# A change to a kernel

A Trainium2 kernel in raw Bass. Each change is traced through the code before it is run; then its result is given, and at the end why.

## The inputs

From the reference program:

~~~python
kernel_name = 'mk_seq_postln_d1_jaxref_r4_9dc92a'
_drawn_inputs = setup_inputs
def setup_inputs(seed: int=0):
    np.random.seed(seed)
    _w = jnp.asarray
    def _L0_attn_setup():
        import jax, jax.numpy as jnp
        import numpy as np
        D_MODEL = 256
        D_STATE = 64
        EXPAND = 2
        D_INNER = D_MODEL * EXPAND
        DT_RANK = 32
        B, L = (4, 1024)
        key = jax.random.key(seed)
        ks = jax.random.split(key, 8)
        s = lambda fan_in: 1.0 / np.sqrt(fan_in)
        return {'x': jax.random.normal(ks[0], (B, L, D_MODEL), dtype=jnp.float32), 'W_in': jax.random.uniform(ks[1], (2 * D_INNER, D_MODEL), minval=-s(D_MODEL), maxval=s(D_MODEL)), 'conv_w': jax.random.uniform(ks[2], (D_INNER, 1, 4), minval=-s(4), maxval=s(4)), 'conv_b': jax.random.uniform(ks[3], (D_INNER,), minval=-s(4), maxval=s(4)), 'W_x': jax.random.uniform(ks[4], (DT_RANK + 2 * D_STATE, D_INNER), minval=-s(D_INNER), maxval=s(D_INNER)), 'W_dt': jax.random.uniform(ks[5], (D_INNER, DT_RANK), minval=-s(DT_RANK), maxval=s(DT_RANK)), 'b_dt': jax.random.uniform(ks[6], (D_INNER,), minval=-s(DT_RANK), maxval=s(DT_RANK)), 'W_out': jax.random.uniform(ks[7], (D_MODEL, D_INNER), minval=-s(D_INNER), maxval=s(D_INNER))}
    _L0_attn_in = _L0_attn_setup()
    def _L0_ffn_setup():
        import jax, jax.numpy as jnp
        import numpy as np
        E = 16
        K = 4
        NG = 4
        TG = 2
        SCALE = 2.5
        NORM_TOPK = True
        H = 256
        I = 128
        SH_I = I * 2
        B, S = (2, 512)
        key = jax.random.key(seed)
        ks = jax.random.split(key, 9)
        def w(k, shape, fan_in):
            return jax.random.normal(k, shape, jnp.float32) * (1.0 / np.sqrt(fan_in))
        return {'hidden_states': jax.random.normal(ks[0], (B, S, H), jnp.float32), 'gate_w': w(ks[1], (E, H), H), 'gate_bias': jnp.zeros((E,), jnp.float32), 'Wg': w(ks[2], (E, I, H), H), 'Wu': w(ks[3], (E, I, H), H), 'Wd': w(ks[4], (E, H, I), I), 'Ws_g': w(ks[5], (SH_I, H), H), 'Ws_u': w(ks[6], (SH_I, H), H), 'Ws_d': w(ks[7], (H, SH_I), SH_I)}
    _L0_ffn_in = _L0_ffn_setup()
    _d = {'L0_attn_x': _L0_attn_in['x'], 'L0_attn_W_in': _L0_attn_in['W_in'], 'L0_attn_conv_w': _L0_attn_in['conv_w'], 'L0_attn_conv_b': _L0_attn_in['conv_b'], 'L0_attn_W_x': _L0_attn_in['W_x'], 'L0_attn_W_dt': _L0_attn_in['W_dt'], 'L0_attn_b_dt': _L0_attn_in['b_dt'], 'L0_attn_W_out': _L0_attn_in['W_out'], 'L0_ffn_gate_w': _L0_ffn_in['gate_w'], 'L0_ffn_gate_bias': _L0_ffn_in['gate_bias'], 'L0_ffn_Wg': _L0_ffn_in['Wg'], 'L0_ffn_Wu': _L0_ffn_in['Wu'], 'L0_ffn_Wd': _L0_ffn_in['Wd'], 'L0_ffn_Ws_g': _L0_ffn_in['Ws_g'], 'L0_ffn_Ws_u': _L0_ffn_in['Ws_u'], 'L0_ffn_Ws_d': _L0_ffn_in['Ws_d']}
    _x0 = _d['L0_attn_x']
    _d['L0_attn_x'] = jax.random.normal(jax.random.fold_in(jax.random.key(seed), 1), (2, 2048, 256), dtype=_x0.dtype)
    del _x0
    return _d
def setup_inputs(seed=0):
    import zlib
    import numpy as np
    out = dict(_drawn_inputs(seed))
    spreads = {'L0_ffn_gate_bias': (0.0, 0.1)}
    factors = {'L0_attn_W_x': 6.592, 'L0_attn_W_dt': 6.322, 'L0_attn_b_dt': 5.03}
    for name, (base, spread) in spreads.items():
        noise = np.random.default_rng([zlib.crc32(name.encode()), seed]).standard_normal(out[name].shape)
        drawn = base * np.exp(spread * noise) if base else spread * noise
        out[name] = jnp.asarray(drawn.astype(out[name].dtype))
    for name, factor in factors.items():
        out[name] = (out[name] * factor).astype(out[name].dtype)
    return out
~~~

## The kernel

This version passes the check below. Parts that the changes do not touch are left out, as marked.

~~~python
import concourse.bass as bass
from concourse import mybir
from contextlib import ExitStack
P = 128
F32 = mybir.dt.float32
F32R = mybir.dt.float32r
BF16 = mybir.dt.bfloat16
I32 = mybir.dt.int32
ALU = mybir.AluOpType
ACT = mybir.ActivationFunctionType
AX_X = mybir.AxisListType.X
EPS = 1e-5
SCALE = 2.5
TOP = 4
# ... lines 15 to 18 left out
EXP_MAX = 2.0 ** 60
def mamba_moe(nc, x_tok, x_T, w_in_T, conv_w, conv_b, w_x_T, w_dt_T, b_dt, w_out_T,
              gate_w_T, gate_bias, wg_T, wu_T, wd_T, ws_g_T, ws_u_T, ws_d_T, out, seq_len):
    N, D = x_tok.shape
    DI = w_in_T.shape[1] // 2
    R = w_dt_T.shape[0]
    TAPS = conv_w.shape[2]
    E, _, I = wg_T.shape
    SH = ws_d_T.shape[0]
    T = 512
    NT = N // T
    SUB = T // P
    KD, KI, KS = D // P, DI // P, SH // P
    NG = 4
    EG = E // NG
    ROW = D + 2 * E
# ... lines 35 to 40 left out
    HTILES = -(-(N // HALVES * TOP // P + E) // (SUB * RING)) * SUB * RING
    NTILES = HALVES * HTILES
    HALO = TAPS - 1
    x_buf = nc.dram_tensor("x_buf", (HALVES * HALF, ROW), F32).ap()
    y_buf = nc.dram_tensor("y_buf", (TOP * N, D), F32).ap()
    with ExitStack() as ctx:
# ... lines 47 to 50 left out
        psum = ctx.enter_context(nc.psum_tensor("psum", [P, 8, T], F32))
        res = sb("res", [P, N // P, D])
        ident = sb("ident", [P, P])
# ... lines 54 to 65 left out
        row, row_end = sb("row", [P, SUB, ROW]), sb("row_end", [P, SUB, ROW])
# ... lines 67 to 77 left out
        raw_d = sb("raw_d", [P, E, D], F32, p0)
        p1sb = lambda name, shape, dt=F32: sb(name, shape, dt, p0)
# ... lines 80 to 95 stand in the diff
        gw_split = p1sb("gw_split", [P, KD, 2 * E], F32R)
        gw_hi, gw_lo = (gw_split[:, :, i * E:(i + 1) * E] for i in range(2))
        wsgu_hi, wsgu_lo = (p1sb(n, [P, KD, 2 * SH], F32R) for n in ("wsgu_hi", "wsgu_lo"))
# ... lines 99 to 105 stand in the diff
        ones = p1sb("ones", [P, P], BF16)
        before = p1sb("before", [P, NG, NG])
        tok_row = p1sb("tok_row", [P, SUB])
        sg = p1sb("sg", [P, KS, T])
        sh = p1sb("sh", [P, KS, T])
# ... lines 111 to 125 left out
        pos8 = top8
        nabove, wsum = p1sb("nabove", [P, SUB]), p1sb("wsum", [P, SUB])
        ones_f = p1sb("ones_f", S3)
        block_start = p1sb("block_start", S3)
        p0.close()
        p2 = ctx.enter_context(ExitStack())
        p2sb = lambda name, shape, dt=F32: sb(name, shape, dt, p2)
        t_hi, t_lo = ([p2sb(f"{n}{i}", [P, KD, T], F32R) for i in range(2)] for n in ("t_hi", "t_lo"))
        g_act = p2sb("g_act", [P, SUB, I])
# ... lines 135 to 137 left out
        assert 4 * KD * T + 2 * SUB * I + 2 * T + 2 * SUB * D == E * KD * 2 * I
        ew_d_lo = p2sb("ew_d_lo", [P, E, D], F32R)
        ew_gu_hi, ew_gu_lo = (p2sb(n, [P, E, KD, 2 * I], F32R) for n in ("ew_gu_hi", "ew_gu_lo"))
        y_id = [p2sb(f"y_id{i}", [P, SUB], I32) for i in range(RING)]
        tiles_in = p2sb("tiles_in", [P, RING, SUB, ROW])
        ew_d_hi = p2sb("ew_d_hi", [P, E, D], F32R)
        y_in = [p2sb(f"y_in{i}", [P, TOP, D]) for i in range(SUB)]
        p2.close()
        p3 = ctx.enter_context(ExitStack())
# ... lines 147 to 159 stand in the diff
            tile_in0 tile_in1 tile_in2 tile_in3 t_mm t_h t_l gu_mm g_silu e_mul at_mm a_h a_l y_mm
# ... lines 161 to 171 left out
        def at_least(eng, name, n):
            if isinstance(n, int) and n <= 0:
                return
            eng.wait_ge(s[name], n)
# ... lines 176 to 179 left out
        NORM_STEPS = 4 + 3 * NEWTON
# ... lines 181 to 189 left out
        def is_first(j, u):
            return isinstance(j, int) and j == 0 and u == 0
        HQ, HB = HTILES // SUB, HTILES // SUB // RING
        NB = HALVES * HB
        HG = HT
# ... lines 195 to 214 left out
        def block_beside(j, u):
            first = isinstance(j, int) and j == NB - HG
# ... lines 217 to 234 left out
        def sum_of(g, i):
            return psum[:, 2 * (g - HG) + i // 2, (i % 2) * D:(i % 2 + 1) * D]
# ... lines 237 to 250 stand in the diff
        def _(sp_):
            sp_.dma_start(win_f, w_in_T.rearrange("(k p) n -> p k n", p=P)).then_inc(s["w_in_in"], 16)
            def load_x(t):
                at_least(sp_, "x_hi_done", t)
                at_least(sp_, "x_lo_done", t)
                sp_.dma_start(xT[:, :, :], x_T.rearrange("(k p) n -> p k n", p=P)[:, :, bass.ds(t * T, T)]) \
                   .then_inc(s["xT_in"], 16)
            def load_tok(t):
                at_least(sp_, "ln_in", 2 * t)
                sp_.dma_start(xtok, x_tok.rearrange("(n p) d -> p n d", p=P)[:, bass.ds(t * SUB, SUB), :]) \
                   .then_inc(s["xtok_in"], 16)
# ... lines 262 to 273 stand in the diff
            for i, w in enumerate((ws_g_T, ws_u_T)):
                sp_.dma_start(wsgu_f[:, :, i * SH:(i + 1) * SH],
                              w.rearrange("(k p) n -> p k n", p=P)).then_inc(s["w_sgu_in"], 16)
            sp_.dma_start(wsd[:, :, :], ws_d_T.rearrange("(k p) n -> p k n", p=P)).then_inc(s["w_sd_in"], 16)
# ... lines 278 to 303 left out
            at_least(sp_, "table_done", 2)
# ... lines 305 to 311 stand in the diff
                              [:, bass.ds(SUB * g + i, 1), :, :].squeeze(1)).then_inc(s[f"y_in{u}"], 16)
            def load_tiles(j, u):
                q, slot, turn, _ = quad(j, u)
                if isinstance(j, int) and j == HB and u == 0:
                    rows_sent(1)
                    at_least(sp_, "table_done", 4)
                at_least(sp_, "y_id_done", SUB * (q - RING + 1))
                for i, first in enumerate(table_values(sp_, tile_at, q, HALVES * HALF - P)):
                    sp_.dma_start(tiles_in[:, slot, i, :], x_buf[bass.ds(first, P), :]) \
                       .then_inc(s[f"tile_in{slot}"], 16)
# ... lines 322 to 337 left out
        def _(pool):
# ... lines 339 to 357 left out
            nc.gpsimd.iota(tile_no[:, :], pattern=[[0, 1]], base=0, channel_multiplier=1,
# ... lines 359 to 382 stand in the diff
                at_least_alone(pool, "routed", t + 1)
                at_least_alone(pool, "row_x", t + 1)
                for b in range(SUB):
                    for k in range(TOP):
                        nc.gpsimd.indirect_dma_start(
                            out=x_buf, out_offset=bass.IndirectOffsetOnAxis(ap=row_id[:, b, k:k + 1], axis=0),
                            in_=row[:, b, :], in_offset=None).then_inc(s["sent"], 16)
            x_low(0)
# ... lines 391 to 397 stand in the diff
                if not first:
# ... lines 399 to 401 left out
                tile(t)
# ... lines 403 to 409 stand in the diff
                                        ALU.subtract).then_inc(s["ew_gu_low"], 1)
# ... lines 411 to 431 left out
        def split_mm(pe, o, w_hi, w_lo, v_hi, v_lo, start, stop):
            pe.matmul(o, w_hi, v_hi, start=start, stop=False)
            pe.matmul(o, w_hi, v_lo, start=False, stop=False)
# ... lines 435 to 456 stand in the diff
                at_least(pe, "x1T_h", t)
                at_least(pe, "x1T_l", t)
# ... lines 459 to 467 stand in the diff
                    o = psum[:, 4 + b // 2, (b % 2) * D:(b % 2 + 1) * D]
                    for c in range(KI):
                        mm = pe.matmul(o, m[:, c, b * P:(b + 1) * P], wout[:, c, :], start=c == 0, stop=c == KI - 1)
                    if b % 2:
                        mm.then_inc(s["wout_mm"], 1)
            def transposes(t):
                for b in range(SUB):
                    at_least(pe, "x1_done", SUB * t + b + 1)
                    for k in range(KD):
                        mm = pe.transpose(psum[:, 4 + k, b * P:(b + 1) * P], x1[:, b, k * P:(k + 1) * P], ident[:, :])
                mm.then_inc(s["xt_mm"], 1)
            def gate(t):
# ... lines 480 to 482 left out
                for b in range(SUB):
                    r = slice(b * P, (b + 1) * P)
                    for k in range(KD):
                        o = psum[:, 3, b * 2 * E:(b + 1) * 2 * E]
                        pe.matmul(o, x1T_hi[:, k, r], gw_split[:, k, :], start=k == 0, stop=False)
                        mm = pe.matmul(o, x1T_lo[:, k, r], gw_split[:, k, :], start=False, stop=k == KD - 1)
# ... lines 489 to 498 left out
            def ranks(t):
# ... lines 500 to 506 left out
                for b in range(SUB):
                    mm = pe.matmul(psum[:, 3, 3 * SUB * E:(3 * SUB + 1) * E], ones[:, :], sel16[:, b, :],
                                   start=b == 0, stop=b == SUB - 1)
                mm.then_inc(s["rank_mm"], 1)
            def shared_down(t):
                at_least(pe, "h_done", KS * (t + 1))
                for b in range(SUB):
                    o = psum[:, 6 + b // 2, (b % 2) * D:(b % 2 + 1) * D]
                    for c in range(KS):
                        mm = pe.matmul(o, sh[:, c, b * P:(b + 1) * P], wsd[:, c, :], start=c == 0, stop=c == KS - 1)
                    if b % 2:
                        mm.then_inc(s["sd_mm"], 1)
            def table_mm(h):
                at_least(pe, "table_step", TABLE_STEPS * (h + 1))
                for i, v in enumerate((tile_ef, tile_row)):
                    mm = pe.matmul(table_bank(h, i), v[:, :], ident[:, 0:HTILES], start=True, stop=True)
                mm.then_inc(s["table_mm"], 1)
# ... lines 524 to 540 stand in the diff
                    ranks(t - 1)
                if not last:
# ... lines 543 to 546 left out
                if not first:
                    shared_down(t - 1)
# ... lines 549 to 559 stand in the diff
            pe.wait_ge(s["gw_l"], 1)
            tile(0, first=True)
            pe.wait_ge(s["tri_ready"], 1)
            pe.wait_ge(s["ones_ready"], 1)
            pe.wait_ge(s["wsgu_h"], 1)
            pe.wait_ge(s["wsgu_l"], 1)
# ... lines 566 to 575 left out
            def turn_x(j, u):
                q, slot, turn, par = quad(j, u)
                at_least(pe, f"tile_in{slot}", 16 * SUB * (turn + 1))
                for k in range(KD):
                    at_least(pe, "t_l", KD * (q - 1) + k + 1)
                    for i in range(SUB):
                        mm = pe.transpose(psum[:, 2 + k, i * P:(i + 1) * P],
# ... lines 583 to 645 left out
            for g in range(HG, HALVES * HG):
                for i, (u, n) in enumerate(slots_of(g)):
                    at_least(pe, "y_paired", SUB * g + i + 1 - len(blocks_behind))
                    terms = (res[:, SUB * g + i, :], y_in[u][:, 0, :], y_in[u][:, 1, :])
                    for k, v in enumerate(terms):
                        mm = pe.matmul(sum_of(g, i), ident[:, :], v, start=k == 0, stop=k == len(terms) - 1)
                    mm.then_inc(s[f"y_used{u}"], 1)
        @block.scalar
        def _(act):
# ... lines 655 to 705 stand in the diff
                at_least(act, "sgu_mm", KS * t)
                A(x1T_hi[:, :, :], psum[:, 4:4 + KD, :], ACT.Copy).then_inc(s["x1T_h"], 1)
            def gate_exp(t):
                at_least(act, "gate_sum", t + 1)
# ... lines 710 to 759 stand in the diff
                    split_x(t + 2)
                if not last:
# ... lines 762 to 764 left out
                if last:
                    copy_row(t, row_end)
                gate_exp(t)
# ... lines 768 to 780 stand in the diff
            act.wait_ge(s["w_sgu_in"], 32)
            A(wsgu_hi[:, :, :], wsgu_f, ACT.Copy).then_inc(s["wsgu_h"], 1)
            act.wait_ge(s["win_l"], 1)
            act.wait_ge(s["wdt_l"], 1)
            act.wait_ge(s["wsgu_l"], 1)
# ... lines 786 to 791 left out
            tile(NT - 1, last=True, more=False)
# ... lines 793 to 799 stand in the diff
                q, slot, turn, par = quad(j, u)
                at_least(act, "t_mm", KD * q + k + 1)
                at_least(act, "gu_mm", q - 1)
                A(t_hi[par][:, k, :], psum[:, 2 + k, :], ACT.Copy).then_inc(s["t_h"], 1)
# ... lines 804 to 849 left out
        def _(dve):
            V = nc.vector
            def f32(ap):
                return ap.bitcast(F32)
            def inverse_root(v, neg_half, half_bits, y, h, name, n):
# ... lines 855 to 859 left out
                V.tensor_scalar(neg_half, v, -0.5, None, ALU.mult).then_inc(s[name], 1)
# ... lines 861 to 863 left out
                for i in range(NEWTON):
                    then(V.tensor_tensor(h, y, y, ALU.mult))
                    then(V.tensor_tensor(h, h, neg_half, ALU.mult))
# ... lines 867 to 903 stand in the diff
                    V.tensor_tensor(m[:, c, :], m[:, c, :], sp[:, c, :], ALU.mult).then_inc(s["y_done"], 1)
# ... lines 905 to 911 stand in the diff
                                           psum[:, 4 + h, :].rearrange("p (b d) -> p b d", d=D),
                                           ALU.mult, ALU.add).then_inc(s["ln_in"], 1)
                for b in range(SUB):
                    at_least(dve, "ln_in", 2 * t + b // 2 + 1)
                    V.bn_stats(stats[:, b, :], x1[:, b, :]).then_inc(s["bn"], 1)
# ... lines 917 to 921 left out
                V.tensor_scalar(var[:, :], mv[:, :, 1], EPS, None, ALU.add).then_inc(s["norm_step"], 1)
                dve.wait_ge(s["norm_step"], n + 1)
                inverse_root(var[:, :], neg_half[:, :], half_bits[:, :], rstd[:, :], newton[:, :], "norm_step", n + 1)
                for b in range(SUB):
                    V.tensor_scalar(x1[:, b, :], x1[:, b, :], mv[:, b, 0:1], rstd[:, b:b + 1],
                                    ALU.subtract, ALU.mult).then_inc(s["x1_done"], 1)
            def x1T_low(t):
                at_least(dve, "x1T_h", t + 1)
                V.tensor_tensor(x1T_lo[:, :, :], psum[:, 4:4 + KD, :], f32(x1T_hi[:, :, :]), ALU.subtract) \
# ... lines 931 to 946 stand in the diff
                done[0] += 1
                ins.then_inc(s["route_step"], 1)
# ... lines 949 to 1060 left out
            def tile(t, first=False, last=False, more=True):
                if not last:
# ... lines 1063 to 1084 stand in the diff
                    if last:
# ... lines 1086 to 1091 left out
                if not first:
                    residual(t - 1)
# ... lines 1094 to 1100 stand in the diff
            V.memset(ones_f[:, :, :], 1.0).then_inc(s["pre_zero"], 1)
            V.memset(block_start[:, :, 1:E], 1.0).then_inc(s["pre_zero"], 1)
            V.memset(block_start[:, :, 0:1], 0.0).then_inc(s["pre_zero"], 1)
# ... lines 1104 to 1114 stand in the diff
            dve.wait_ge(s["wsgu_h"], 1)
            V.tensor_tensor(wsgu_lo[:, :, :], wsgu_f, f32(wsgu_hi[:, :, :]), ALU.subtract).then_inc(s["wsgu_l"], 1)
# ... lines 1117 to 1172 left out
            def norm(k):
                first, n = norm_blocks(k)
                steps = NORM_STEPS * k
# ... lines 1176 to 1188 left out
            def iteration(j, u):
# ... lines 1190 to 1192 left out
                if u + 2 < quads_left(j):
# ... lines 1194 to 1200 stand in the diff
                    if u == RING - 1:
# ... lines 1202 to 1266 left out
~~~

## The check

Each version is built for the chip and then run in the instruction-level simulator with its race detector on. The run must end, and the outputs must be finite and agree with the reference within bounds. A version can fail by a data race, a semaphore race, a deadlock, NaN or inf, wrong values, a read of memory that it has not written, or a refusal by the build. The simulator fills memory that was never written with NaN and refuses most reads of bytes that still belong to an earlier tile.

## Change 1, to the kernel above

~~~diff
--- before.py
+++ after.py
@@ -80,16 +80,17 @@
         win_hi, win_lo = (p1sb(n, [P, KD, 2 * DI], F32R) for n in ("win_hi", "win_lo"))
         xT = p1sb("xT", [P, KD, T])
         x_hi, x_lo = (p1sb(n, [P, KD, T], F32R) for n in ("x_hi", "x_lo"))
-        xs = p1sb("xs", [P, KI, HALO + T])
         xc = p1sb("xc", [P, KI, T])
         zs = p1sb("zs", [P, KI, T])
         m = p1sb("m", [P, KI, T])
         sp = p1sb("sp", [P, KI, T])
-        wx = p1sb("wx", [P, KI, 2 * R])
-        wdt_hi = p1sb("wdt_hi", [2 * R, DI], F32R)
-        wdt_lo = p1sb("wdt_lo", [R, DI], F32R)
+        KDT = 3 * R + 2
+        wx = p1sb("wx", [P, KI, 3 * R])
+        wdt = p1sb("wdt", [KDT, DI], F32R)
         wout = p1sb("wout", [P, KI, D])
-        dt = p1sb("dt", [2 * R, T], F32R)
+        dt = p1sb("dt", [KDT, T], F32R)
+        halo_x = p1sb("halo_x", [P, KI, HALO])
+        halo_3, halo_2, halo_1 = (p1sb(f"halo_{n}", [P, KI, n]) for n in (3, 2, 1))
         x1 = p1sb("x1", [P, SUB, D])
         x1T_hi, x1T_lo = (p1sb(n, [P, KD, T], F32R) for n in ("x1T_hi", "x1T_lo"))
         gw = p1sb("gw", [P, KD, E])
@@ -99,7 +100,6 @@
         wsd = p1sb("wsd", [P, KS, D])
         cw_taps = p1sb("cw_taps", [P, KI, TAPS])
         cbias = p1sb("cbias", [P, KI])
-        dtbias = p1sb("dtbias", [P, KI])
         gbias = p1sb("gbias", [P, E])
         keep = p1sb("keep", [P, NT])
         tri = p1sb("tri", [P, P], BF16)
@@ -147,13 +147,14 @@
         y_in += [sb(f"y_in{i}", [P, TOP, D], F32, p3) for i in range(SUB, 2 * SUB)]
         win_f = sp[:, :, :].rearrange("p a b -> p (a b)").rearrange("p (k n) -> p k n", k=KD)
         wsgu_f = sh[:, :, :]
-        wdt_f = sg[0:2 * R, 0, :]
+        wdt_f = sg[0:KDT, 0, :]
         names = """w_in_in w_x_in w_dt_in w_out_in gate_in w_sgu_in w_sd_in consts_in
-            win_h win_l wdt_h wdt_l gw_h gw_l wsgu_h wsgu_l
+            win_h win_l wdt_h wdt_l wdt_step gw_h gw_l wsgu_h wsgu_l
             ones_ready keep_one keep_ready pre_zero id_zero id_ready tri_one tri_ready before_one before_ready const_ready
-            xT_in xtok_in x_hi_done x_lo_done s1_mm s1_evac halo_done conv_step tap_done conv_step_pool xc_done m_done
-            wx_mm dt_hi dt_lo wdt_mm exp_done exp_clamped ln_done sp_done y_done
-            wout_mm ln_in bn bn_mv norm_step x1_done x1_twice xt_mm x1T_h x1T_l
+            xT_in xtok_in x_hi_done x_lo_done x_mm z_mm x_evac z_evac halo_in halo_step halo_done conv_step halo_added
+            xc_done m_done
+            wx_mm dt_hi dt_lo dt_ones wdt_mm abs_done exp_done ln_done sp_done y_done
+            wout_mm ln_in bn bn_mv norm_step x1_done xt_mm x1T_h x1T_l
             gate_mm gate_sum gate_exp route_step sel_done rank_mm routed row_x sent
             sgu_mm ssilu h_done sd_mm res_done
             raw_in table_step table_mm table_done pad_at_done pad_ready pads_out ew_hi ew_gu_low ew_d_low
@@ -237,14 +238,10 @@
         PART = E // 4
         gu_parts = [slice(i * PART, (i + 1) * PART) for i in range(4)]
         d_parts = [slice(0, E // 2), slice(E // 2, E)]
-        CONV_DVE = KI // 2
-        STEPS_DVE, STEPS_POOL = HALO * CONV_DVE, HALO * (KI - CONV_DVE)
-        tap_out = [sg[:, 0, :], sg[:, 1, :], sh[:, 0, :], sh[:, 1, :], zs[:, 2, :], zs[:, 3, :]]
-        assert len(tap_out) == STEPS_POOL
-        def tap_added(eng, t, n):
-            if isinstance(t, int) and not 0 < t < NT:
-                return
-            at_least(eng, "conv_step_pool", STEPS_POOL * t + n)
+        HALO_STEPS = 5
+        def x_bank(c):
+            return c % 2
+        Z_BANK = 2
         block = ctx.enter_context(nc.Block())
         taps = cw_taps
         @block.sync
@@ -262,12 +259,15 @@
             load_x(0)
             sp_.dma_start(cw_taps[:, :, :], conv_w).then_inc(s["consts_in"], 16)
             sp_.dma_start(cbias[:, :], conv_b).then_inc(s["consts_in"], 16)
-            sp_.dma_start(dtbias[:, :], b_dt).then_inc(s["consts_in"], 16)
             sp_.dma_start(gbias[:, :], gate_bias.to_broadcast([P, E])).then_inc(s["consts_in"], 16)
-            for i in range(2):
+            for i in range(3):
                 sp_.dma_start(wx[:, :, i * R:(i + 1) * R],
                               w_x_T.rearrange("(k p) n -> p k n", p=P)[:, :, 0:R]).then_inc(s["w_x_in"], 16)
                 sp_.dma_start(wdt_f[i * R:(i + 1) * R, :], w_dt_T).then_inc(s["w_dt_in"], 16)
+            with nc.allow_non_contiguous_dma(reason="one row of 512 biases, once"):
+                for i in range(2):
+                    sp_.dma_start(wdt_f[3 * R + i:3 * R + i + 1, :].rearrange("o (c p) -> o c p", p=P),
+                                  b_dt.rearrange("p c -> c p").unsqueeze(0)).then_inc(s["w_dt_in"], 16)
             sp_.dma_start(wout[:, :, :], w_out_T.rearrange("(k p) n -> p k n", p=P)).then_inc(s["w_out_in"], 16)
             load_tok(0)
             sp_.dma_start(gw[:, :, :], gate_w_T.rearrange("(k p) n -> p k n", p=P)).then_inc(s["gate_in"], 16)
@@ -305,7 +305,6 @@
             at_least(sp_, "wout_mm", 2 * NT)
             at_least(sp_, "xt_mm", NT)
             at_least(sp_, "row_x", NT)
-            at_least(sp_, "x1_twice", NT)
             def load_results(g, i, u, n):
                 at_least(sp_, f"y_used{u}", n - 1)
                 sp_.dma_start(y_in[u][:, :, :], y_buf.rearrange("(k n p) d -> p n k d", k=TOP, p=P)
@@ -359,24 +358,17 @@
                            allow_small_or_imprecise_dtypes=True).then_inc(s["const_ready"], 1)
             nc.gpsimd.memset(pad_row[:, 0:D + E], 0.0)
             nc.gpsimd.memset(pad_row[:, D + E:ROW], float(TOP * N)).then_inc(s["pad_ready"], 1)
-            def conv(t):
-                for n in range(STEPS_POOL):
-                    c = CONV_DVE + n // HALO
-                    at_least(pool, "tap_done", STEPS_POOL * (t - 1) + n + 1)
-                    if n % HALO:
-                        tap_added(pool, t, n)
-                    nc.gpsimd.tensor_tensor(xc[:, c, :], xc[:, c, :], tap_out[n], ALU.add) \
-                             .then_inc(s["conv_step_pool"], 1)
             def gate_product(t):
                 for c in range(KI):
                     at_least(pool, "xc_done", KI * t + c + 1)
-                    at_least(pool, "s1_evac", 2 * KI * t + KI + c + 1)
+                    at_least(pool, "z_evac", KI * t + c + 1)
                     if c == 0:
                         at_least(pool, "wout_mm", 2 * t)
                     nc.gpsimd.tensor_tensor(m[:, c, :], xc[:, c, :], zs[:, c, :], ALU.mult).then_inc(s["m_done"], 1)
             def x_low(t):
                 at_least(pool, "x_hi_done", t + 1)
-                at_least(pool, "s1_mm", 2 * KI * t)
+                at_least(pool, "x_mm", KI * t)
+                at_least(pool, "z_mm", KI * t)
                 nc.gpsimd.tensor_tensor(x_lo[:, :, :], xT[:, :, :], x_hi[:, :, :].bitcast(F32), ALU.subtract) \
                          .then_inc(s["x_lo_done"], 1)
             def send(t, row=row, row_id=row_id):
@@ -391,7 +383,6 @@
             x_low(1)
             gate_product(0)
             def tile(t, first=False, more=True):
-                conv(t + 1)
                 gate_product(t + 1)
                 if more:
                     x_low(t + 2)
@@ -403,7 +394,7 @@
             tile(NT - 2, more=False)
             for i in range(len(gu_parts)):
                 r = gu_parts[i]
-                if i >= len(gu_parts) // 2:
+                if i >= 1:
                     at_least(pool, "wout_mm", 2 * NT)
                 at_least(pool, "ew_hi", i + 1)
                 nc.gpsimd.tensor_tensor(ew_gu_lo[:, r, :, :], raw_gu[:, r, :, :], ew_gu_hi[:, r, :, :].bitcast(F32),
@@ -435,22 +426,30 @@
             return pe.matmul(o, w_lo, v_hi, start=False, stop=stop)
         @block.tensor
         def _(pe):
-            def in_proj(t, chunks):
-                for j in chunks:
-                    if j == 0:
-                        at_least(pe, "x_hi_done", t + 1)
-                        at_least(pe, "x_lo_done", t + 1)
-                    at_least(pe, "s1_evac", 2 * KI * t + j - 1)
-                    for k in range(KD):
-                        mm = split_mm(pe, psum[:, j % 2, :], win_hi[:, k, j * P:(j + 1) * P],
-                                      win_lo[:, k, j * P:(j + 1) * P], x_hi[:, k, :], x_lo[:, k, :],
-                                      k == 0, k == KD - 1)
-                    mm.then_inc(s["s1_mm"], 1)
+            def project(o, t, j):
+                for k in range(KD):
+                    mm = split_mm(pe, o, win_hi[:, k, j * P:(j + 1) * P], win_lo[:, k, j * P:(j + 1) * P],
+                                  x_hi[:, k, :], x_lo[:, k, :], k == 0, k == KD - 1)
+                return mm
+            def x_proj(t, c):
+                if c == 0:
+                    at_least(pe, "x_hi_done", t + 1)
+                    at_least(pe, "x_lo_done", t + 1)
+                at_least(pe, "conv_step", HALO * (KI * t + c - 1))
+                at_least(pe, "halo_in", KI * t + c - 1)
+                project(psum[:, x_bank(c), :], t, c).then_inc(s["x_mm"], 1)
+            def z_proj(t, c):
+                if c == 0:
+                    at_least(pe, "dt_lo", t)
+                else:
+                    at_least(pe, "z_evac", KI * t + c)
+                project(psum[:, Z_BANK, :], t, KI + c).then_inc(s["z_mm"], 1)
             def dt_in(t):
-                at_least(pe, "dt_lo", t)
+                at_least(pe, "z_evac", KI * (t + 1))
                 for c in range(KI):
                     at_least(pe, "xc_done", KI * t + c + 1)
-                    mm = pe.matmul(psum[0:2 * R, 2, :], wx[:, c, :], xc[:, c, :], start=c == 0, stop=c == KI - 1)
+                    mm = pe.matmul(psum[0:3 * R, Z_BANK, :], wx[:, c, :], xc[:, c, :],
+                                   start=c == 0, stop=c == KI - 1)
                 mm.then_inc(s["wx_mm"], 1)
             def dt_out(t, chunks):
                 at_least(pe, "dt_lo", t + 1)
@@ -459,9 +458,8 @@
                 for c in chunks:
                     if c >= 2:
                         at_least(pe, "sp_done", KI * t + c - 1)
-                    pe.matmul(psum[:, 4 + c % 2, :], wdt_hi[:, c * P:(c + 1) * P], dt[:, :], start=True, stop=False)
-                    pe.matmul(psum[:, 4 + c % 2, :], wdt_lo[:, c * P:(c + 1) * P], dt[0:R, :],
-                              start=False, stop=True).then_inc(s["wdt_mm"], 1)
+                    pe.matmul(psum[:, 4 + c % 2, :], wdt[:, c * P:(c + 1) * P], dt[:, :],
+                              start=True, stop=True).then_inc(s["wdt_mm"], 1)
             def out_proj(t):
                 at_least(pe, "y_done", KI * (t + 1))
                 for b in range(SUB):
@@ -524,17 +522,24 @@
             def tile(t, first=False, last=False):
                 dt_out(t, range(0, 2))
                 if not last:
-                    in_proj(t + 1, range(0, KI))
+                    x_proj(t + 1, 0)
+                    x_proj(t + 1, 1)
                 dt_out(t, range(2, KI))
+                if not last:
+                    z_proj(t + 1, 0)
                 if not first:
                     shared_up(t - 1, 0)
                 if not last:
-                    in_proj(t + 1, range(KI, KI + 2))
+                    z_proj(t + 1, 1)
+                    x_proj(t + 1, 2)
                 out_proj(t)
                 if not last:
-                    in_proj(t + 1, range(KI + 2, 2 * KI))
+                    x_proj(t + 1, 3)
+                    z_proj(t + 1, 2)
                 if not first:
                     shared_up(t - 1, 1)
+                if not last:
+                    z_proj(t + 1, 3)
                 if last:
                     table_mm(0)
                 if not first and not last:
@@ -549,11 +554,18 @@
                 gate(t)
             pe.wait_ge(s["win_h"], 1)
             pe.wait_ge(s["win_l"], 1)
-            in_proj(0, range(2 * KI))
-            pe.wait_ge(s["w_x_in"], 32)
+            for c in range(2):
+                x_proj(0, c)
+            for c in range(2):
+                z_proj(0, c)
+            for c in range(2, KI):
+                x_proj(0, c)
+                z_proj(0, c)
+            pe.wait_ge(s["w_x_in"], 48)
             dt_in(0)
             pe.wait_ge(s["wdt_h"], 1)
             pe.wait_ge(s["wdt_l"], 1)
+            pe.wait_ge(s["dt_ones"], 1)
             pe.wait_ge(s["w_out_in"], 16)
             pe.wait_ge(s["id_ready"], 1)
             pe.wait_ge(s["gw_h"], 1)
@@ -655,51 +667,41 @@
             A = nc.scalar.activation
             def split_x(t):
                 at_least(act, "xT_in", 16 * (t + 1))
-                at_least(act, "s1_mm", 2 * KI * t)
+                at_least(act, "x_mm", KI * t)
+                at_least(act, "z_mm", KI * t)
                 A(x_hi[:, :, :], xT[:, :, :], ACT.Copy).then_inc(s["x_hi_done"], 1)
             def conv_in(t, chunks):
                 for c in chunks:
-                    at_least(act, "s1_mm", 2 * KI * t + c + 1)
+                    at_least(act, "x_mm", KI * t + c + 1)
                     at_least(act, "halo_done", t + 1)
                     at_least(act, "m_done", KI * t)
                     at_least(act, "wx_mm", t)
-                    A(xs[:, c, HALO:HALO + T], psum[:, c % 2, :], ACT.Copy)
-                    A(xc[:, c, :], psum[:, c % 2, :], ACT.Identity, bias=cbias[:, c:c + 1],
-                      scale=taps[:, c, HALO:HALO + 1]).then_inc(s["s1_evac"], 1)
-            def taps_out(t, steps):
-                for n in steps:
-                    c, k = CONV_DVE + n // HALO, n % HALO
-                    at_least(act, "s1_evac", 2 * KI * t + c + 1)
-                    at_least(act, "m_done", KI * t)
-                    at_least(act, "h_done", KS * (t - 2))
-                    at_least(act, "sd_mm", 2 * (t - 2))
-                    A(tap_out[n], xs[:, c, k:k + T], ACT.Copy, scale=taps[:, c, k:k + 1]).then_inc(s["tap_done"], 1)
+                    A(xc[:, c, :], psum[:, x_bank(c), :], ACT.Identity, bias=cbias[:, c:c + 1],
+                      scale=taps[:, c, HALO:HALO + 1]).then_inc(s["x_evac"], 1)
+                    A(halo_x[:, c, :], psum[:, x_bank(c), T - HALO:T], ACT.Copy).then_inc(s["halo_in"], 1)
             def silu_z(t, chunks):
                 for c in chunks:
-                    if c >= 2:
-                        tap_added(act, t, len(tap_out) - KI + c + 1)
-                    at_least(act, "s1_mm", 2 * KI * t + KI + c + 1)
+                    at_least(act, "z_mm", KI * t + c + 1)
                     at_least(act, "m_done", KI * t)
-                    A(zs[:, c, :], psum[:, c % 2, :], ACT.Silu).then_inc(s["s1_evac"], 1)
-            def silu_xc(t):
-                for c in range(KI):
-                    if c < CONV_DVE:
-                        at_least(act, "conv_step", STEPS_DVE * t + HALO * (c + 1))
-                    else:
-                        at_least(act, "conv_step_pool", STEPS_POOL * t + HALO * (c - CONV_DVE + 1))
+                    A(zs[:, c, :], psum[:, Z_BANK, :], ACT.Silu).then_inc(s["z_evac"], 1)
+            def silu_xc(t, chunks):
+                for c in chunks:
+                    at_least(act, "halo_added", 2 * t + c // 2 + 1)
                     A(xc[:, c, :], xc[:, c, :], ACT.Silu).then_inc(s["xc_done"], 1)
             def dt_high(t):
                 at_least(act, "wx_mm", t + 1)
                 at_least(act, "wdt_mm", KI * t)
-                A(dt[:, :], psum[0:2 * R, 2, :], ACT.Copy).then_inc(s["dt_hi"], 1)
-            def exps(t, chunks):
+                A(dt[0:3 * R, :], psum[0:3 * R, Z_BANK, :], ACT.Copy).then_inc(s["dt_hi"], 1)
+            def log_part(t, chunks):
                 for c in chunks:
                     at_least(act, "wdt_mm", KI * t + c + 1)
                     at_least(act, "y_done", KI * t)
-                    A(sp[:, c, :], psum[:, 4 + c % 2, :], ACT.Exp, bias=dtbias[:, c:c + 1]).then_inc(s["exp_done"], 1)
-            def logs(t, chunks):
+                    A(sp[:, c, :], psum[:, 4 + c % 2, :], ACT.Abs).then_inc(s["abs_done"], 1)
                 for c in chunks:
-                    at_least(act, "exp_clamped", KI * t + c + 1)
+                    at_least(act, "abs_done", KI * t + c + 1)
+                    A(sp[:, c, :], sp[:, c, :], ACT.Exp, scale=-1.0).then_inc(s["exp_done"], 1)
+                for c in chunks:
+                    at_least(act, "exp_done", KI * t + c + 1)
                     A(sp[:, c, :], sp[:, c, :], ACT.Ln, bias=1.0).then_inc(s["ln_done"], 1)
             def x1T_high(t):
                 at_least(act, "xt_mm", t + 1)
@@ -710,50 +712,50 @@
                 A(score[:, :, :], score[:, :, :], ACT.Exp, scale=-1.0).then_inc(s["gate_exp"], 1)
             def shared_silu(t, i):
                 at_least(act, "sgu_mm", KS * t + i + 1)
-                tap_added(act, t + 2, i + 1)
                 A(sg[:, i, :], psum[:, 6, :], ACT.Silu).then_inc(s["ssilu"], 1)
             def copy_row(t, row=row):
                 at_least(act, "x1_done", SUB * (t + 1))
                 if row is not row_end:
                     at_least(act, "sent", 16 * SUB * TOP * t)
+                    at_least(act, "res_done", 2 * t)
                 A(row[:, :, 0:D], x1[:, :, :], ACT.Copy).then_inc(s["row_x"], 1)
-                A(res[:, bass.ds(t * SUB, SUB), :], x1[:, :, :], ACT.Copy, scale=2.0).then_inc(s["x1_twice"], 1)
             def weights_high(i):
                 at_least(act, "raw_in", 16 * 3 * E)
-                at_least(act, "s1_mm", 2 * KI * NT)
+                at_least(act, "x_mm", KI * NT)
+                at_least(act, "z_mm", KI * NT)
                 at_least(act, "m_done", KI * NT)
                 at_least(act, "wx_mm", NT)
                 A(ew_gu_hi[:, gu_parts[i], :, :], raw_gu[:, gu_parts[i], :, :], ACT.Copy).then_inc(s["ew_hi"], 1)
             def tile(t, first=False, last=False, more=True):
-                exps(t, range(0, 2))
-                if not last:
-                    conv_in(t + 1, range(0, 1))
-                logs(t, range(0, 2))
-                if not last:
-                    conv_in(t + 1, range(1, KI))
-                exps(t, range(2, KI))
-                if not last:
-                    taps_out(t + 1, range(0, 1))
-                logs(t, range(2, KI))
-                if not last:
-                    taps_out(t + 1, range(1, STEPS_POOL))
+                log_part(t, range(0, 2))
+                if not last:
+                    conv_in(t + 1, range(0, 2))
+                log_part(t, range(2, KI))
                 if last:
                     weights_high(0)
+                if not last:
+                    silu_z(t + 1, range(0, 1))
                 if not first:
                     shared_silu(t - 1, 0)
+                if not last:
+                    silu_z(t + 1, range(1, 2))
                 if last:
                     weights_high(1)
                 if not last:
-                    silu_z(t + 1, range(0, 2))
+                    conv_in(t + 1, range(2, 3))
+                    silu_xc(t + 1, range(0, 2))
                 if not first:
                     copy_row(t - 1)
                 if last:
                     weights_high(2)
                 if not last:
-                    silu_xc(t + 1)
-                    silu_z(t + 1, range(2, KI))
+                    conv_in(t + 1, range(3, KI))
+                    silu_z(t + 1, range(2, 3))
                 if not first:
                     shared_silu(t - 1, 1)
+                if not last:
+                    silu_z(t + 1, range(3, KI))
+                    silu_xc(t + 1, range(2, KI))
                 if last:
                     weights_high(3)
                 if more:
@@ -768,13 +770,16 @@
             act.wait_ge(s["w_in_in"], 16)
             A(win_hi[:, :, :], win_f, ACT.Copy).then_inc(s["win_h"], 1)
             split_x(0)
-            act.wait_ge(s["consts_in"], 64)
-            conv_in(0, range(KI))
-            silu_z(0, range(KI))
+            act.wait_ge(s["consts_in"], 48)
+            conv_in(0, range(0, 2))
+            silu_z(0, range(0, 2))
+            for c in range(2, KI):
+                conv_in(0, range(c, c + 1))
+                silu_z(0, range(c, c + 1))
             split_x(1)
-            silu_xc(0)
-            act.wait_ge(s["w_dt_in"], 32)
-            A(wdt_hi[:, :], wdt_f, ACT.Copy).then_inc(s["wdt_h"], 1)
+            silu_xc(0, range(KI))
+            act.wait_ge(s["w_dt_in"], 80)
+            A(wdt[:, :], wdt_f, ACT.Copy).then_inc(s["wdt_h"], 1)
             dt_high(0)
             act.wait_ge(s["gate_in"], 16)
             A(gw_hi, gw[:, :, :], ACT.Copy).then_inc(s["gw_h"], 1)
@@ -793,7 +798,6 @@
             shared_silu(NT - 1, 0)
             shared_silu(NT - 1, 1)
             at_least(act, "row_x", NT)
-            at_least(act, "x1_twice", NT)
             for r in d_parts:
                 A(ew_d_hi[:, r, :], raw_d[:, r, :], ACT.Copy).then_inc(s["ew_hi"], 1)
             def x_high(j, u, k):
@@ -867,37 +871,47 @@
                     then(V.scalar_tensor_tensor(y, h, 1.5, y, ALU.add, ALU.mult))
                 return n
             def halo(t):
-                at_least(dve, "conv_step", STEPS_DVE * t)
-                at_least(dve, "conv_step_pool", STEPS_POOL * t)
-                at_least(dve, "s1_evac", 2 * KI * (t - 1) + KI)
-                V.tensor_scalar(xs[:, :, 0:HALO], xs[:, :, T:T + HALO], keep[:, bass.ds(t, 1)], None, ALU.mult) \
-                 .then_inc(s["halo_done"], 1)
-            def conv(t, chunks):
-                for c in chunks:
-                    for k in range(HALO):
-                        n = STEPS_DVE * t + HALO * c + k
-                        if k == 0:
-                            at_least(dve, "s1_evac", 2 * KI * t + c + 1)
-                            at_least(dve, "halo_done", t + 1)
-                        elif c < CONV_DVE:
-                            at_least(dve, "conv_step", n)
-                        else:
-                            at_least(dve, "conv_step_pool", n - STEPS_DVE)
-                        V.scalar_tensor_tensor(xc[:, c, :], xs[:, c, k:k + T], taps[:, c, k:k + 1], xc[:, c, :],
-                                               ALU.mult, ALU.add).then_inc(s["conv_step"] if c < CONV_DVE else s["conv_step_pool"], 1)
+                n = HALO_STEPS * t
+                at_least(dve, "halo_in", KI * t)
+                at_least(dve, "halo_added", 2 * t)
+                for h, k in ((halo_3, 0), (halo_2, 1), (halo_1, 2)):
+                    ins = V.scalar_tensor_tensor(h[:, :, :], halo_x[:, :, k:HALO], keep[:, bass.ds(t, 1)],
+                                                 taps[:, :, k:k + 1].to_broadcast([P, KI, HALO - k]),
+                                                 ALU.mult, ALU.mult)
+                    ins.then_inc(s["halo_step"], 1)
+                at_least(dve, "halo_step", n + 2)
+                V.tensor_tensor(halo_3[:, :, 0:2], halo_3[:, :, 0:2], halo_2[:, :, :], ALU.add) \
+                 .then_inc(s["halo_step"], 1)
+                at_least(dve, "halo_step", n + 4)
+                V.tensor_tensor(halo_3[:, :, 0:1], halo_3[:, :, 0:1], halo_1[:, :, :], ALU.add) \
+                 .then_inc(s["halo_step"], 1)
+                at_least(dve, "halo_step", n + HALO_STEPS)
+                V.tensor_copy(halo_2[:, 0, 0:1], halo_1[:, 0, :]).then_inc(s["halo_done"], 1)
+            def conv(t, c):
+                n = HALO * (KI * t + c)
+                at_least(dve, "x_evac", KI * t + c + 1)
+                at_least(dve, "halo_in", KI * t + c + 1)
+                for d in range(1, HALO + 1):
+                    if d > 1:
+                        at_least(dve, "conv_step", n + d - 1)
+                    V.scalar_tensor_tensor(xc[:, c, d:T], psum[:, x_bank(c), 0:T - d],
+                                           taps[:, c, HALO - d:HALO - d + 1], xc[:, c, d:T],
+                                           ALU.mult, ALU.add).then_inc(s["conv_step"], 1)
+            def conv_halo(t, i):
+                at_least(dve, "conv_step", HALO * (KI * t + 2 * i + 2))
+                at_least(dve, "halo_step", HALO_STEPS * (t + 1))
+                c = slice(2 * i, 2 * i + 2)
+                V.tensor_tensor(xc[:, c, 0:HALO], xc[:, c, 0:HALO], halo_3[:, c, :], ALU.add) \
+                 .then_inc(s["halo_added"], 1)
             def dt_low(t):
                 at_least(dve, "dt_hi", t + 1)
                 V.tensor_tensor(dt[R:2 * R, :], psum[R:2 * R, 2, :], f32(dt[R:2 * R, :]), ALU.subtract) \
                  .then_inc(s["dt_lo"], 1)
-            def clamp(t, chunks):
-                for c in chunks:
-                    at_least(dve, "exp_done", KI * t + c + 1)
-                    V.tensor_scalar(sp[:, c, :], sp[:, c, :], EXP_MAX, None, ALU.min).then_inc(s["exp_clamped"], 1)
             def softplus(t, chunks):
                 for c in chunks:
                     at_least(dve, "ln_done", KI * t + c + 1)
-                    V.scalar_tensor_tensor(sp[:, c, :], psum[:, 4 + c % 2, :], dtbias[:, c:c + 1], sp[:, c, :],
-                                           ALU.add, ALU.max).then_inc(s["sp_done"], 1)
+                    V.scalar_tensor_tensor(sp[:, c, :], psum[:, 4 + c % 2, :], 0.0, sp[:, c, :],
+                                           ALU.max, ALU.add).then_inc(s["sp_done"], 1)
                 for c in chunks:
                     at_least(dve, "sp_done", KI * t + c + 1)
                     at_least(dve, "m_done", KI * t + c + 1)
@@ -905,7 +919,6 @@
             def layer_norm(t):
                 at_least(dve, "xtok_in", 16 * (t + 1))
                 at_least(dve, "row_x", t)
-                at_least(dve, "x1_twice", t)
                 for h in range(2):
                     at_least(dve, "wout_mm", 2 * t + h + 1)
                     V.scalar_tensor_tensor(x1[:, 2 * h:2 * h + 2, :], xtok[:, 2 * h:2 * h + 2, :], 2.0,
@@ -931,16 +944,15 @@
                  .then_inc(s["x1T_l"], 1)
             def shared_act(t, i):
                 at_least(dve, "ssilu", KS * t + i + 1)
-                tap_added(dve, t + 2, KS + i + 1)
                 at_least(dve, "sd_mm", 2 * t)
                 V.tensor_tensor(sh[:, i, :], sg[:, i, :], psum[:, 7, :], ALU.mult).then_inc(s["h_done"], 1)
-            def residual(t):
+            def residual(t, row=row):
+                at_least(dve, "row_x", t + 1)
                 for h in range(2):
                     at_least(dve, "sd_mm", 2 * t + h + 1)
-                    at_least(dve, "x1_twice", t + 1)
-                    r = res[:, bass.ds(t * SUB + 2 * h, 2), :]
-                    V.tensor_tensor(r, r, psum[:, 6 + h, :].rearrange("p (b d) -> p b d", d=D), ALU.add) \
-                     .then_inc(s["res_done"], 1)
+                    V.scalar_tensor_tensor(res[:, bass.ds(t * SUB + 2 * h, 2), :], row[:, 2 * h:2 * h + 2, 0:D], 2.0,
+                                           psum[:, 6 + h, :].rearrange("p (b d) -> p b d", d=D),
+                                           ALU.mult, ALU.add).then_inc(s["res_done"], 1)
             done = [0]
             STEPS = 45
             def step(ins, t, wait=True, alone=False):
@@ -1063,22 +1075,24 @@
                     halo(t + 1)
                 if not first:
                     route(t - 1)
-                clamp(t, range(0, 2))
+                softplus(t, range(0, 2))
+                if not last:
+                    conv(t + 1, 0)
+                softplus(t, range(2, KI))
+                if not last:
+                    conv(t + 1, 1)
+                    conv_halo(t + 1, 0)
                 if not first:
                     pick(t - 1)
-                softplus(t, range(0, 2))
-                if not last:
-                    conv(t + 1, range(0, 1))
-                clamp(t, range(2, KI))
-                softplus(t, range(2, KI))
-                if not last:
-                    conv(t + 1, range(1, 2))
-                if not first:
                     shared_act(t - 1, 0)
                     if last:
                         table(0)
                     if not last:
                         choose(t - 1)
+                if not last:
+                    conv(t + 1, 2)
+                    conv(t + 1, 3)
+                    conv_halo(t + 1, 1)
                 layer_norm(t)
                 if not first:
                     shared_act(t - 1, 1)
@@ -1094,7 +1108,8 @@
             dve.wait_ge(s["win_h"], 1)
             V.tensor_tensor(win_lo[:, :, :], win_f, f32(win_hi[:, :, :]), ALU.subtract).then_inc(s["win_l"], 1)
             V.memset(keep[:, :], 1.0).then_inc(s["keep_one"], 1)
-            V.memset(xs[:, :, T:T + HALO], 0.0).then_inc(s["keep_one"], 1)
+            V.memset(halo_x[:, :, :], 0.0).then_inc(s["keep_one"], 1)
+            V.memset(dt[3 * R:KDT, :].bitcast(F32), 1.0).then_inc(s["dt_ones"], 1)
             dve.wait_ge(s["keep_one"], 2)
             for t in range(0, NT, seq_len // T):
                 V.memset(keep[:, t:t + 1], 0.0).then_inc(s["keep_ready"], 1)
@@ -1104,11 +1119,23 @@
             for v in ends:
                 V.memset(v[:, 0:8], 0.0).then_inc(s["pre_zero"], 1)
             dve.wait_ge(s["keep_ready"], N // seq_len)
-            dve.wait_ge(s["consts_in"], 64)
+            dve.wait_ge(s["consts_in"], 48)
             halo(0)
-            conv(0, range(KI))
+            for c in range(KI):
+                conv(0, c)
+                if c % 2:
+                    conv_halo(0, c // 2)
             dve.wait_ge(s["wdt_h"], 1)
-            V.tensor_tensor(wdt_lo[:, :], wdt_f[0:R, :], f32(wdt_hi[0:R, :]), ALU.subtract).then_inc(s["wdt_l"], 1)
+            dve.wait_ge(s["id_ready"], 1)
+            low, bias = slice(2 * R, 3 * R), slice(3 * R, KDT)
+            V.tensor_tensor(wdt_f[bias, :], wdt_f[bias, :], f32(wdt[bias, :]), ALU.subtract).then_inc(s["wdt_step"], 1)
+            V.tensor_scalar(wdt[bias, :], f32(wdt[bias, :]), ident[bias, 3 * R:3 * R + 1], None, ALU.mult) \
+             .then_inc(s["wdt_step"], 1)
+            dve.wait_ge(s["wdt_step"], 2)
+            V.scalar_tensor_tensor(wdt[bias, :], wdt_f[bias, :], ident[bias, 3 * R + 1:3 * R + 2], f32(wdt[bias, :]),
+                                   ALU.mult, ALU.add).then_inc(s["wdt_step"], 1)
+            dve.wait_ge(s["wdt_step"], 3)
+            V.tensor_tensor(wdt[low, :], wdt_f[low, :], f32(wdt[low, :]), ALU.subtract).then_inc(s["wdt_l"], 1)
             dt_low(0)
             dve.wait_ge(s["gw_h"], 1)
             V.tensor_tensor(gw_lo, gw[:, :, :], f32(gw_hi), ALU.subtract).then_inc(s["gw_l"], 1)
@@ -1194,7 +1221,7 @@
                     for k in range(KD):
                         x_low(j, u + 2, k)
                 if is_first(j, u):
-                    residual(NT - 1)
+                    residual(NT - 1, row_end)
                 act_low(j, u)
                 result_rows(j, u, experts)
                 if isinstance(j, int) and j == 0:
~~~

### Trace

1. The hunks, in order.
- Pools: `xs`, `wdt_hi`, `wdt_lo` and `dtbias` go. `wdt` and `dt` have KDT = 98 rows, `wx` has 3R = 96 columns, and four halo buffers are added. All sit in p0, so every later p0 address moves.
- Names: `wdt_f` is `sg[0:98, 0, :]`; new semaphores `x_mm z_mm x_evac z_evac halo_in halo_step halo_added dt_ones abs_done wdt_step`; `x1_twice` goes.
- SP: three copies of `wx` and `w_dt`, two bias rows, and the `x1_twice` wait goes.
- Pool: `conv` goes; the low weights wait for `wout_mm` from `i >= 1`.
- PE: x in banks 0/1, z in bank 2, one matmul in `dt_out`, new order in `tile`.
- ACT: `conv_in`, `log_part`, `silu_xc`, `copy_row`, and the `d_parts` guard.
- DVE: `halo`, `conv`, `conv_halo`, `softplus`, `residual`, the bias split.

2. Counts. `consts_in` has 3 DMAs = 48, `w_x_in` 3 = 48, `w_dt_in` 3 + 2 = 80. All waits agree.

3. Are the 98 rows right? `wdt` rows 0:64 are high and 64:96 become low. `dt` is high, low, high, with ones from the memset at partition 96. For the bias, step 1 leaves the remainder in `wdt_f`. Step 2 multiplies by `ident[96:98, 96]`, which keeps row 96. Step 3, after `wdt_step` 2, adds the remainder times `ident[96:98, 97]` to row 97. `wdt_l` comes after `wdt_step` 3, and PE also waits for `dt_ones`. Starts 64 and 96 are quadrant starts. The arithmetic closes.

4. Halo. Output j takes tap k from `halo_x[j+k]`: k=0 gives 3 columns, k=1 gives 2, k=2 gives 1. The adds wait for n+2 and n+4. `halo_done` follows n+5, so ACT overwrites `halo_x` only after its readers. Steps d = 1..3 of `conv` use tap 3-d on `psum[0:T-d]`, which is the causal convolution.

5. Banks. `x_proj(t, c)` waits for `conv_step` 3(4t+c-1) and `halo_in` 4t+c-1. For t=0, c=2 that is 3 and 1, meaning chunk 0 has left bank 0. For t=7, c=3 it is 90 and 30, meaning chunk 1 of tile 7 has left bank 1. DVE reads a bank only after `halo_in`, when ACT has left it. Bank 2: `z_proj` c waits for `z_evac` 4t+c, `dt_in` for 4(t+1), and the next tile's first z for `dt_lo`. No collision here.

6. Is there a cycle in a middle tile? PE issues x0 and x1. ACT evacuates them after `log_part(0:2)`, and DVE convolves after `softplus(0:2)`. x2 needs conv 0 and x3 needs conv 1; both precede `pick` on DVE. z3 needs the evacuation of z2, which on ACT follows `conv_in` of chunk 3 and not conv 2. `copy_row(t-1)` needs `residual(t-2)`, from the end of the preceding DVE tile. No cycle in the printed lines.

7. The moved addresses. p0 closes and p2 reuses its bytes. The assertion `== E * KD * 2 * I` makes the first p2 group as large as the raw gate/up weights, and `ew_d_lo` has the size of `raw_d`. So `ew_gu_hi` should start where `win_hi` starts. Call that byte 0 per partition.
New p0: win 0-16384, xT/x_hi/x_lo to 28672, xc to 36864, zs to 45056, m to 53248, sp to 61440, wx (1536) to 62976, wdt (2048) to 65024, wout to 69120, dt to 71168, halos (144) to 71312, x1 to 75408, x1T_hi to 79504, x1T_lo to 83600, gw and gw_split to 83984, wsgu_hi to 88080, wsgu_lo to 92176, wsd to 94224. About 0.8 KB of small buffers follows (16 to 64 bytes several times, `tri` and `ones` 256 each), then sg at about 94990-99090 and sh to about 103180.
p2: ew_gu_hi 0-32768, ew_gu_lo to 65536, y_id (64) to 65600, tiles_in (4 slots of 4608, with RING 4) to 84032, ew_d_hi (16384) to 100416. Padding moves these by tens of bytes only.

8. Does that layout hold? Test it on the passing version, where x1 began at 28672 + 8240 + 32768 + 1024 + 4096 + 4096 + 2048 = 80944. There tiles_in reached only into x1, and its load waits for `wout_mm`, `xt_mm`, `row_x` and `x1_twice`, exactly the readers of wout and x1. ew_d_hi then ended at 100416, inside wsgu_lo (97712-101808), before wsd, and its guard was `shared_silu(NT - 1, 1)` (hence `sgu_mm` 16), `row_x`, `x1_twice`. The new `i >= 1` fits as well: part 1 of ew_gu_lo, 40960-49152, now reaches `m` at 45056. The layout agrees with three separate guards.

9. ew_gu parts now. ew_gu_hi part 3 reaches xc, guarded by `m_done` and `wx_mm`. ew_gu_lo part 0 covers the xc tail and the first half of zs, covered through `ew_hi`. Parts 1 to 3 cover the rest of zs, m, sp, wx, wdt and the start of wout, covered by `wout_mm` 16. Closed.

10. ew_d_hi now, 84032-100416. Its second half, from 92224, covers nearly all of wsd, all of sg and the first part of sh. The writer on ACT:
`shared_silu(NT - 1, 1)`, `at_least(act, "row_x", NT)`, then `A(ew_d_hi[:, r, :], ...)`.
Readers still outstanding: `shared_act(7, 1)` on DVE reads `sg[:, 1, :]` only after the `ssilu` of that last ACT instruction. `shared_down(7)` on PE waits for `h_done` 16 and then reads `sh` and `wsd`. Nothing printed makes ACT wait for `h_done` 16 or `sd_mm` 16. The old guard covered only readers up to wsgu_lo. ACT goes straight on and overwrites bytes that DVE and PE have yet to read. The Trainium skill's overview page says engines run in parallel and order only through semaphores. This is unordered on every schedule.

11. tiles_in has the same fault. Slot 2 (74816-79424) lies on x1T_hi and slot 3 on x1T_lo, gw_split and the first bytes of wsgu_hi. SP's printed waits, `table_done` 2, `wout_mm` 16, `xt_mm` 8 and `row_x` 8, do not include `gate_mm` or `sgu_mm` of tile 7. `gate(7)` and `shared_up(7, ·)` read x1T after the transposes. The first loads have `y_id_done` bound SUB*(q-3) <= 0, so no wait there. Lines 278 to 303 are left out, but they stand before these waits and step 10 does not depend on them.

12. Weighing. Projection, halo, softplus and bias logic close. The shrink of p0 by 9632 bytes slid wsd, sg, sh and x1T under p2 tiles whose guards were written for the old addresses. The race detector should report a write from ACT or from an SP DMA against PE or DVE reads near the end of the first phase. Wrong values or a foreign-bytes refusal would be the second form of the same fault. The forecast is a data race.

Verdict before the run: it fails with a data race (chance of passing: 8 in 100).

### Result

The version read memory that it had not written, or went out of bounds.

~~~text
RuntimeError: Attempt to read data for sbuf tensor x1T_hi (id: 46) accessed memory that's potentially conflicting with
  - tiles_in (line 48, 
~~~

## Trying a fix

Step 11 found it: `tiles_in` slot 2 is loaded over `x1T_hi` (id 46) while tile 7 still needs it; the message is cut after "line 48". A 9632-byte spacer before `x1` restores the guarded addresses and also mends step 10, without new waits among unprinted lines.

~~~diff
--- before.py
+++ after.py
@@ -92,4 +92,5 @@
         halo_x = p1sb("halo_x", [P, KI, HALO])
         halo_3, halo_2, halo_1 = (p1sb(f"halo_{n}", [P, KI, n]) for n in (3, 2, 1))
+        p2_spacer = p1sb("p2_spacer", [P, 2408])
         x1 = p1sb("x1", [P, SUB, D])
         x1T_hi, x1T_lo = (p1sb(n, [P, KD, T], F32R) for n in ("x1T_hi", "x1T_lo"))
~~~

With `x1` at 80944, `x1T_hi` begins at 85040, beyond `tiles_in` at 84032, and `wsd` begins at 101808, beyond `ew_d_hi` at 100416. The existing waits then cover both. The first-phase pool ends near 116400, under the later pool's 116800, so space should hold. No wait is added, hence no new cycle. The risk is a numerical or ordering fault in the rewritten arithmetic, or a guard in an unprinted line, that this message hid. Chance of passing: 77 in 100.

The patched version passed the check.

The run confirms that the spacer removes the refusal and that the new arithmetic holds; the patched version was not run on a chip. The fault is cured by placement, with no order added. The message names neither the slot nor the reader: slot 2 and tile 7 come from the computed addresses and the printed waits, and lines 278 to 303 of SP are left out. It gives up the gap that the change opened in p0. The `ew_d_hi` overlap was never tested alone. The address dependence stays unwritten: a layout assertion, or waits in SP and ACT, would be the place to mend.

## Why change 1 failed

The rule that decides the case is the one that the simulator's message shows: most reads of bytes that another tensor has taken, made through their former owner, are refused. The Trainium skill's overview calls unsynchronised access to the same memory a real hazard, so a chip can be harmed too; not run.

Before the change the protection was one of placement. `tiles_in` ended inside `x1`, whose users SP's waits cover, and no wait before the loads of `tiles_in` had to cover the late readers of the transposed activations. Only `ew_d_hi` lay on those, and its guard covers them.

The trace in hindsight. Step 11 reached the reported pair. Step 12 went wrong: it ranked a race report first and called "a foreign-bytes refusal" the "second form of the same fault". The two tensors come from different scopes, p0 and p2, that share bytes, and the check also refuses reads of bytes that belong to another tensor. A read of `x1T_hi` after `tiles_in` takes the bytes fits that refusal directly, so it deserved the first rank.

Step 10 describes another overlap than the one reported. By the printed lines that of `ew_d_hi` with `wsd`, `sg` and `sh` is unordered, but the message does not name it, so no run shows it. The patched version does not have it: by the declared sizes `wsd` starts 1392 bytes beyond the end of `ew_d_hi`.

The sums in steps 7 and 8 recount correctly, apart from padding.

To carry over. When a change resizes buffers in a region that later tensors reuse, recompute which old tensors each later one covers, and check that the first writer of the overlapping bytes waits for the last uses of those, reads and writes alike. Expect a late read of reused bytes to be refused as foreign memory in this simulator, not only reported as a race.
